# A change to a kernel

A Trainium2 kernel in raw Bass. Each change is traced through the code before it is run; then its result is given, and at the end why.

## The inputs

The reference program's inputs, by name, type and shape:

~~~text
x: float32 [3125, 64]
src: int32 [53125]
dst: int32 [53125]
edge_attr_8: float32 [53125, 8]
L0_gnn_Wq: float32 [64, 64]
L0_gnn_bq: float32 [64]
L0_gnn_Wk: float32 [64, 64]
L0_gnn_bk: float32 [64]
L0_gnn_Wv: float32 [64, 64]
L0_gnn_bv: float32 [64]
L0_gnn_Wo: float32 [64, 64]
L0_gnn_bo: float32 [64]
L1_gnn_W_P_w: float32 [64, 128]
L1_gnn_W_P_b: float32 [128]
L1_gnn_W_pos: float32 [1, 128]
L1_gnn_qT: float32 [2, 128, 128]
L1_gnn_kT: float32 [2, 128, 128]
L1_gnn_vT: float32 [2, 128, 128]
L1_gnn_ln_scale: float32 [2, 128]
L1_gnn_ln_bias: float32 [2, 128]
L1_gnn_inv_w: float32 [128, 64]
L1_gnn_inv_b: float32 [64]
~~~

## The kernel

This version passes the check below. Parts that the changes do not touch are left out, as marked.

~~~python
# ... lines 1 to 3 stand in the diff
P = 128
N = 3125
E = 53125
D0, H0 = 64, 8
DM, H1 = 128, 4
LAYERS = 2
NB = -(-N // P)
NPAD = NB * P
TG = 4
SLOTS = 4
RING = 10
HI = 32
W0P = 2 + H0
VW0 = 96
PB = 512 // VW0
NP = -(-NB // PB)
BIG = 1.0e38
CB = 4
EC = -(-E // P)
TAIL = E - (EC - 1) * P
# ... lines 24 to 30 stand in the diff
FAR = -1000
CLAMPED = "the vector engine clamps the block numbers to the last block"
PC = EC // 4
STEPS = 3
# ... lines 35 to 45 stand in the diff
    per, first = 4 * (2 * NB + 1) // STEPS // 4, 4 * NG // 4
    at = lambda n: min(CG, max(0, (n - per) * CG // (first - per - 3)))
    return range(at(g), at(g + 1))
assert turned_groups(NG - 1).stop == CG
assert all(m // (PC // EG) < (g + 1) * STEPS // (2 * NB + 1) for g in range(NG) for m in turned_groups(g))
def build(nc, x, src, dst, edge_attr, wq, bq, wk, bk, wv, bv, wo, bo, wp, wpb, wpos, qT, kT, vT,
          ln_scale, ln_bias, inv_w, inv_b, out):
    f32, i32, f16, bf16 = mybir.dt.float32, mybir.dt.int32, mybir.dt.float16, mybir.dt.bfloat16
    ALU = mybir.AluOpType
    ACT = mybir.ActivationFunctionType
    AX = mybir.AxisListType
    ds = bass.ds
    ctx = ExitStack()
    with ctx:
        def sb(name, shape, dt=f32):
# ... lines 61 to 63 left out
        def sem(name):
            return ctx.enter_context(nc.semaphore(name))
        def sems(name, n):
            return [sem(f"{name}{k}") for k in range(n)]
        sorted_d = dram("sorted_d", [P * T, W0P])
        segT0_d = dram("segT0_d", [T, P], bf16)
        segT1_d = dram("segT1_d", [T, P], bf16)
        kv0_d = dram("kv0_d", [NPAD, 2 * D0])
        kv1_d = [dram(f"kv1_{l}_d", [NPAD, 2 * DM]) for l in range(LAYERS)]
        ident = sb("ident", [P, P])
        ident16 = sb("ident16", [P, P], f16)
# ... lines 75 to 77 left out
        after = sb("after", [P, P])
        iota = sb("iota", [P, P])
        iota16 = sb("iota16", [P, P], f16)
        ones16 = sb("ones16", [P, P], f16)
        node = sb("node", [P, 1])
        S0 = sb("S0", [P, T, W0P])
        rows0 = sb("rows0", [P, EC], i32)
# ... lines 85 to 89 left out
        span0 = sb("span0", [1, HI], i32)
        lane1 = sb("lane1", [P, EC], f16)
        low1 = sb("low1", [P, EC], f16)
        high1 = sb("high1", [P, EC], f16)
        back1 = sb("back1", [P, EC])
# ... lines 95 to 98 left out
        def taker(tensor, taken):
            at = [taken]
            def take(*shape, dt=f32):
                size = 1
                for n in shape:
                    size *= n
                words = size if dt in (f32, i32) else -(-size // 2)
                ap = tensor[:, at[0]:at[0] + words]
                at[0] += words
                if dt is not f32:
                    ap = ap.bitcast(dt)[:, 0:size]
                if len(shape) == 2:
                    ap = ap.rearrange("p (a b) -> p a b", a=shape[0])
                if len(shape) == 3:
                    ap = ap.rearrange("p (a b c) -> p a b c", a=shape[0], b=shape[1])
                return ap
            return take
        take = taker(arena, 18944)
        src1, dst1 = take(EC, dt=i32), take(EC, dt=i32)
        digit_i = take(EC, dt=i32)
        khi, klo = take(EC, dt=f16), take(EC, dt=f16)
        keyc = take(EC)
# ... lines 121 to 137 stand in the diff
        ge0 = take(T)[0:HI]
        step0 = take(NP - 1, T)[32:33]
        attr = work[:, P:P + EC * H0].rearrange("p (a b) -> p a b", a=EC)
        kvst = attr.rearrange("p a b -> p (a b)")[:, 0:NB * 2 * D0].rearrange("p (a b) -> p a b", a=NB)
        take = taker(arena, 0)
        hs_early, sq_early = take(NB, D0), take(NB, D0)
        take = taker(arena, FREE * TG * D0)
        blk_f = take(EC, dt=f16)
        tot1, cnt1, end1, base1, ge1 = take(NB), take(NB), take(NB), take(NB), take(T)[0:NB]
        cnt1_i = take(NB, dt=i32)
        sel1, endp1 = take(NB)[0:NB], take(2)[0:NB, 0:1]
        word_i = take(EC, dt=i32)
        A1 = take(NB, EC, dt=f16)
        M1 = take(NB, PC)
        place1 = take(EC, dt=i32)
        place_f = take(EC)
# ... lines 154 to 157 left out
        take = taker(arena, 0)
        emb = take(NB, DM)
        res = take(NB, DM)
        embT = take(2, CB * P)
        dev = take(2, CB, DM)
# ... lines 163 to 166 left out
        take = taker(work, 0)
# ... lines 168 to 171 left out
        take = taker(work, 2 * TG * P)
        bwd = take(H0 + 1, T + 2)
        bwd_flat = bwd.rearrange("p a b -> p (a b)")
        take = taker(work, 2 * TG * P + 4 * BC * P // 2 + 2 * TG * DM)
        vw0 = take(2, TG, VW0)
        take = taker(work, 2 * TG * P + 4 * BC * P // 2 + 2 * TG * DM)
        lanes = take(2 * INV, EG, P, dt=f16)
# ... lines 179 to 195 left out
        hT = kv_flat[0:D0 + 2, 0:NPAD]
        near = SLOTS * TG * 2 * D0
        kv_near = kv_flat[:, 0:near].rearrange("p (a b c) -> p a b c", a=SLOTS, b=TG)
        take = taker(kv_flat, near)
        stairs = take(INV, EG, T, dt=f16)
# ... lines 201 to 205 left out
        take = taker(chunks, 0)
# ... lines 207 to 216 left out
        PS = ctx.enter_context(nc.psum_tensor("PS", [P, 8 * 512], f32))
        banks = [PS[:, n * 512:(n + 1) * 512] for n in range(8)]
# ... lines 219 to 226 left out
        s_oh = sem("s_oh")
        s_ohu = sem("s_ohu")
        s_scan = sem("s_scan")
        s_tiles = sem("s_tiles")
        s_starts = sem("s_starts")
        s_seed = sem("s_seed")
        s_look0 = sem("s_look0")
        s_ge0 = sem("s_ge0")
        s_blk0 = sem("s_blk0")
        s_span = sem("s_span")
        s_at = sem("s_at")
        s_ats = sem("s_ats")
        s_diag = sem("s_diag")
        s_bc = sem("s_bc")
        s_look = sem("s_look")
# ... lines 242 to 248 stand in the diff
        s_sc0 = sem("s_sc0")
# ... lines 250 to 255 stand in the diff
        s_scan1 = sem("s_scan1")
        s_place1 = sem("s_place1")
        s_ge1 = sem("s_ge1")
        s_blk1 = sem("s_blk1")
        s_row1 = sem("s_row1")
        s_lane1 = sem("s_lane1")
        s_stair = sem("s_stair")
        s_turn1 = sem("s_turn1")
        s_x = sem("s_x")
        s_w = sem("s_w")
        s_zero = sem("s_zero")
        s_var = sem("s_var")
        s_std = sem("s_std")
        s_hn = sem("s_hn")
# ... lines 270 to 327 left out
        s_yT = sem("s_yT")
        s_fin = sem("s_fin")
        s_add = sem("s_add")
        s_kv0 = sems("s_kv0_", SLOTS)
        s_kv1 = sems("s_kv1_", RING)
        s_segb0 = sems("s_segb0_", 4)
        s_segb1 = sems("s_segb1_", 4)
        vcount = [0]
        def vstep(ins):
            vcount[0] += 1
            ins.then_inc(s_v, 1)
            nc.vector.wait_ge(s_v, vcount[0])
        def since(eng, semaphore, value):
            if value > 0:
# ... lines 342 to 350 stand in the diff
        COUNTS, BEFORE = banks[7][:, 0:NB], banks[7][:, 32:32 + NB]
        BLOCKS1 = banks[7][:, 0:T]
        def loads_sync(sp):
            most = (EC - 1) * P
            sp.wait_ge(s_tail, 1)
            for to, at in ((src1, src), (dst1, dst)):
                sp.dma_start(to[:, 0:EC - 1], at[0:most].rearrange("(p t) -> p t", p=P)).then_inc(s_ends, 16)
                sp.dma_start(to[0:TAIL, EC - 1:EC], at[most:E].rearrange("(p t) -> p t", t=1)
                             ).then_inc(s_ends, 16)
            load_x(sp)
            sp.dma_start(attr[:, 0:EC - 1, :], edge_attr[0:most].rearrange("(p t) h -> p t h", p=P)
                         ).then_inc(s_attr, 16)
            sp.dma_start(attr[0:TAIL, EC - 1, :], edge_attr[most:E]).then_inc(s_attr, 16)
            load_weights(sp)
            sp.wait_ge(s_pat, 1)
            sp.dma_start(sorted_d.rearrange("(p t) w -> p t w", p=P), S0[:, :, :]).then_inc(s_fill, 16)
# ... lines 367 to 381 stand in the diff
            vstep(nc.vector.tensor_copy(khi, digit_i))
            vstep(nc.vector.tensor_scalar(digit_i, dst1, P - 1, None, ALU.bitwise_and))
            vstep(nc.vector.tensor_copy(klo, digit_i))
            nc.vector.tensor_scalar(keyc, dst1, -2048.0, None, ALU.add).then_inc(s_key, 1)
        def payload_vector(dve):
            dve.wait_ge(s_key, 1)
            dve.wait_ge(s_fill, 16)
            nc.vector.tensor_scalar(S0[:, 0:EC, 0:1], dst1.unsqueeze(2), 1.0, None, ALU.add)
            nc.vector.tensor_copy(S0[:, 0:EC, 1:2].bitcast(i32), src1.unsqueeze(2)).then_inc(s_pay, 1)
        def sort_vector(dve):
            for g in range(NEG):
                since(dve, s_ohu, g - 1)
                onehots(g, g % 2)
            payload_vector(dve)
            dve.wait_ge(s_ohu, NEG)
            vstep(nc.vector.tensor_copy(cnt, H))
            vstep(nc.vector.tensor_tensor_scan(incl, ones[0:HI, :], cnt, 0.0, ALU.mult, ALU.add))
            nc.vector.tensor_tensor(seed, incl, cnt, ALU.subtract).then_inc(s_seed, 1)
            vstep(nc.vector.tensor_scalar(tiles_i, incl[:, P - 1:P], float(P - 1), None, ALU.add))
            vstep(nc.vector.tensor_scalar(tiles_i, tiles_i, 7, None, ALU.logical_shift_right))
# ... lines 402 to 417 stand in the diff
                    onehots(g + 1, 1 - b)
                for j in range(EG):
                    c = g * EG + j
                    u, k = c // 2, c % 2
                    if k == 0:
                        since(dve, s_first, u - 1)
                        dve.wait_ge(s_bc, u + 1)
                    nc.vector.scalar_tensor_tensor(
                        scr[:, u % 2, k, 0:(k + 1) * P], KEYS[u % 2][:, 0:(k + 1) * P], keyc[:, c:c + 1],
                        ones_below[:, (1 - k) * P:2 * P], ALU.is_equal, ALU.mult,
# ... lines 428 to 457 stand in the diff
            vstep(nc.vector.tensor_scalar(blk_bc, BLOCKS0, float(NB - 1), None, ALU.min))
            nc.vector.tensor_copy(blk0, blk_bc[0:1, :])
            for k in range(NP - 1):
                done = nc.vector.tensor_scalar(step0[:, k, :], blk_bc[32:33, :], float(PB * (k + 1)), float(512 - PB * VW0),
                                               ALU.is_ge, ALU.mult)
            vstep(done)
            for k in range(1, NP - 1):
                vstep(nc.vector.tensor_tensor(step0[:, 0, :], step0[:, 0, :], step0[:, k, :], ALU.add))
            vstep(nc.vector.scalar_tensor_tensor(off0, blk_bc[32:33, :], float(VW0), step0[:, 0, :], ALU.mult,
                                                 ALU.add))
            nc.vector.tensor_copy(span0[:, :], SPAN).then_inc(s_span, 1)
            vstep(nc.vector.tensor_scalar(blk_bc, blk_bc, float(P), 1.0, ALU.mult, ALU.add))
        def sort_tensor(pe):
            nc.tensor.matmul(H, zeros16[:, 0:HI], zeros16, start=True, stop=True, skip_group_check=True)
            def count(b, j):
                return nc.tensor.matmul(H, A16[:, b, j, :], B16[:, b, j, :], start=False,
                                        stop=True, skip_group_check=True)
            for g in range(NEG):
                pe.wait_ge(s_oh, g + 1)
# ... lines 477 to 480 left out
            nc.tensor.matmul(H, ident[0:HI, 0:HI], seed, start=True, stop=True,
                             skip_group_check=True).then_inc(s_h, 1)
            pe.wait_ge(s_tiles, 1)
            nc.tensor.matmul(STARTS, above[0:HI, 0:HI], tiles_f, start=True, stop=True).then_inc(s_starts, 1)
            def transposes(g, b):
                pe.wait_ge(s_oh, NEG + g + 1)
                since(pe, s_ats, g)
                for j in range(EG):
                    done = nc.tensor.transpose(ATP[:, j, :], A16[:, b, j, :], ident16[:, :])
                done.then_inc(s_at, 1)
            pe.wait_ge(s_look0, 1)
            nc.tensor.matmul(SPAN, look[:, 1:2], ident[0:HI, 0:HI], start=True, stop=True)
            pe.wait_ge(s_ge0, 1)
            nc.tensor.matmul(BLOCKS0, ones[0:HI, :], ge0, start=True, stop=True).then_inc(s_blk0, 1)
# ... lines 495 to 504 stand in the diff
                    pe.wait_ge(s_hs, u + 1)
                    count(b, 2 * k)
                    count(b, 2 * k + 1).then_inc(s_h, 1)
                    pe.wait_ge(s_diag, u + 1)
                    since(pe, s_first, u - 1)
                    at = (2 * u) % (2 * EG)
# ... lines 511 to 526 stand in the diff
            nc.scalar.copy(S0[:, 0:EC - 1, 2:W0P], attr[:, 0:EC - 1, :])
            nc.scalar.copy(S0[0:TAIL, EC - 1, 2:W0P], attr[0:TAIL, EC - 1, :]).then_inc(s_paya, 1)
            act.wait_ge(s_paya, 1)
        def sort_scalar(act):
            act.wait_ge(s_key, 1)
            def diagonals(u):
                for c in (2 * u, 2 * u + 1):
                    done = nc.scalar.activation(diag[:, c % (2 * EG), :], ident16[:, :], ACT.Copy,
                                                scale=keyc[:, c:c + 1])
# ... lines 536 to 546 stand in the diff
            transposed(0, 0)
            for g in range(NEG):
                for k in range(EG // 2):
                    u = g * (EG // 2) + k
                    if u + 1 < EC // 2:
                        since(act, s_look, u)
                        table(u + 2, (u + 1) % 2)
                    if g + 1 < NEG:
                        since(act, s_bc, u - 1)
                        diagonals(u + EG // 2)
                if g + 1 < NEG:
# ... lines 558 to 564 stand in the diff
                    in_=S0[0:n, c, :], in_offset=None).then_inc(s_sc0, 16)
        def scatters_gpsimd(gp):
            gp.wait_ge(s_fill, 16)
            gp.wait_ge(s_pay, 1)
            gp.wait_ge(s_paya, 1)
            for q in range(NQ):
                scatter0_gpsimd(gp, q)
        def group_vector(dve):
            vstep(nc.vector.tensor_scalar(word_i, src1, 7, None, ALU.logical_shift_right))
            vstep(nc.vector.tensor_copy(blk_f, word_i))
            vstep(nc.vector.tensor_scalar(word_i, src1, P - 1, None, ALU.bitwise_and))
            vstep(nc.vector.scalar_tensor_tensor(place_f, dst1, float(P), word_i, ALU.mult, ALU.add))
            vstep(nc.vector.tensor_scalar(back1[:, :], src1, float(NPAD), None, ALU.is_lt))
            vstep(nc.vector.scalar_tensor_tensor(place1, place_f, 1.0, back1[:, :], ALU.add, ALU.mult))
            vstep(nc.vector.tensor_scalar(word_i, place1, LOW - 1, None, ALU.bitwise_and))
# ... lines 580 to 583 left out
            for b in range(NB):
                done = nc.vector.tensor_scalar(A1[:, b, :], blk_f, float(b), None, ALU.is_equal, ALU.add,
# ... lines 586 to 588 left out
            vstep(nc.vector.tensor_scalar(cnt1_i, COUNTS, float(P - 1), None, ALU.add))
# ... lines 590 to 592 left out
            vstep(nc.vector.tensor_tensor(base1, end1, cnt1, ALU.subtract))
            vstep(nc.vector.scalar_tensor_tensor(base1, base1, float(P), BEFORE, ALU.mult, ALU.add))
# ... lines 595 to 599 left out
            vstep(nc.vector.tensor_scalar(blk1, BLOCKS1[64:65, :], float(NB - 1), None, ALU.min))
        def group_step(dve, k, n):
            cols = slice(k * PC, (k + 1) * PC)
            if n < NB:
                if n == 0:
                    since(dve, s_row1, k)
                    if k == 0:
                        dve.wait_ge(s_tot1, 1)
                nc.vector.tensor_tensor_scan(M1[:, n, :], ones1, A1[:, n, cols], base1[:, n:n + 1],
                                             ALU.mult, ALU.add).then_inc(s_scan1, 1)
            elif n < 2 * NB:
# ... lines 611 to 614 left out
                nc.vector.tensor_tensor(M1[:, b, :], M1[:, b, :], A1[:, b, cols], ALU.mult).then_inc(s_place1, 1)
            else:
                dve.wait_ge(s_place1, (k + 1) * NB)
                vstep(nc.vector.tensor_reduce(place_f[:, cols], M1.rearrange("p b t -> p t b"), AX.X, ALU.add))
                vstep(nc.vector.tensor_copy(place1[:, cols], place_f[:, cols]))
                vstep(nc.vector.tensor_scalar(digit1, place1[:, cols], 7, None, ALU.logical_shift_right))
                nc.vector.tensor_scalar(back1[:, cols], digit1, -1.0, 0.5, ALU.mult, ALU.add)
                vstep(nc.vector.tensor_scalar(word_i[:, cols], place1[:, cols], P - 1, None, ALU.bitwise_and))
                nc.vector.tensor_copy(lane1[:, cols], word_i[:, cols]).then_inc(s_row1, 1)
                dve.wait_ge(s_row1, k + 1)
        def lanes_vector(dve, m):
            s = 2 * (m % INV)
            since(dve, s_turn1, m - INV + 1)
            for j in range(EG):
                c = m * EG + j
                for n, word in enumerate((low1, high1)):
                    done = nc.vector.tensor_scalar(lanes[:, s + n, j, :], iota16[:, :], lane1[:, c:c + 1],
                                                   word[:, c:c + 1], ALU.is_equal, ALU.mult)
            done.then_inc(s_lane1, 1)
        def stairs_scalar(act, m):
            act.wait_ge(s_row1, m * EG // PC + 1)
            since(act, s_turn1, m - INV + 1)
# ... lines 637 to 641 left out
        def turn_tensor(pe, m):
# ... lines 643 to 645 left out
            for j in range(EG):
                c = m * EG + j
                for n in range(2):
                    done = nc.tensor.matmul(STAIRS[n], lanes[:, s + n, j, :], stairs[:, m % INV, j, :], start=c == 0,
                                            stop=c == EC - 1)
            done.then_inc(s_turn1, 1)
        def turned_vector(dve):
# ... lines 653 to 661 left out
            for n in range(2):
                nc.vector.tensor_tensor(words[n][:, 0:1], sums[n][:, 0:1], sums[n][:, T - 1:T], ALU.add)
                done = nc.vector.tensor_tensor(words[n][:, 1:T], sums[n][:, 1:T], sums[n][:, 0:T - 1], ALU.subtract)
            vstep(done)
            vstep(nc.vector.scalar_tensor_tensor(word, words[1], float(LOW), words[0], ALU.mult, ALU.add))
            vstep(nc.vector.tensor_scalar(none, word, 0.0, float(FAR), ALU.is_equal, ALU.mult))
            vstep(nc.vector.tensor_scalar(word, word, 0.5, -1.0, ALU.mult, ALU.add))
            vstep(nc.vector.tensor_scalar(word_n, word, 0.0, None, ALU.max))
            vstep(nc.vector.tensor_scalar(S1[:, :, 0:1], word_n.unsqueeze(2), P - 1, None, ALU.bitwise_and))
            vstep(nc.vector.tensor_tensor(S1[:, :, 0:1], S1[:, :, 0:1], none.unsqueeze(2), ALU.add))
            nc.vector.tensor_scalar(S1[:, :, 1:2], word_n.unsqueeze(2), 7, None,
# ... lines 673 to 686 left out
        def constants_gpsimd(gp):
            kw = dict(allow_small_or_imprecise_dtypes=True)
            nc.gpsimd.memset(src1[:, EC - 1:EC], NPAD)
            nc.gpsimd.memset(dst1[:, EC - 1:EC], NPAD).then_inc(s_tail, 1)
# ... lines 691 to 693 left out
            nc.gpsimd.iota(iota16[:, :], [[1, P]], base=0, channel_multiplier=0, **kw)
            nc.gpsimd.iota(iota_t, [[1, T]], base=0, channel_multiplier=0, **kw).then_inc(s_const, 1)
            nc.gpsimd.memset(eps[:, :], 1e-6).then_inc(s_zero, 1)
            gstep(nc.gpsimd.memset(S0[:, :, :], 0.0))
            nc.gpsimd.memset(S0[:, :, 0:1], float(FAR)).then_inc(s_pat, 1)
        def constants_vector(dve):
# ... lines 700 to 703 left out
            nc.vector.tensor_scalar(ident[:, :], diff, 0.0, None, ALU.is_equal)
            nc.vector.tensor_scalar(ident16[:, :], diff, 0.0, None, ALU.is_equal)
            nc.vector.tensor_scalar(below[:, :], diff, 0.0, None, ALU.is_lt)
            nc.vector.tensor_scalar(after[:, :], diff, 1.0, None, ALU.is_equal)
            nc.vector.tensor_scalar(node[:, :], diff[:, 0:1], -1.0, None, ALU.mult)
            nc.vector.tensor_scalar(above[:, :], diff, 0.0, None, ALU.is_gt).then_inc(s_mask, 1)
            dve.wait_ge(s_mask, 1)
        def load_weights(sp):
# ... lines 712 to 716 left out
            for n, (m, v) in enumerate(((wq, bq), (wk, bk), (wv, bv))):
# ... lines 718 to 724 left out
            for l in range(LAYERS):
                for n, m in enumerate((qT, kT, vT)):
# ... lines 727 to 734 left out
        def load_x(sp):
# ... lines 736 to 738 left out
            sp.dma_start(xs[0:N - full, NB - 1, :], x[full:N]).then_inc(s_x, 16)
        def norm_vector(dve, n, dev_h, dev_sq):
# ... lines 741 to 744 left out
            vstep(nc.vector.tensor_tensor(dev_h, xs[:, :, :],
                                          mean[:, :].unsqueeze(2).to_broadcast([P, NB, D0]), ALU.subtract))
# ... lines 747 to 750 left out
            vstep(nc.vector.reciprocal(var[:, :], var[:, :]))
            vstep(nc.vector.tensor_tensor(dev_h, dev_h,
                                          var[:, :].unsqueeze(2).to_broadcast([P, NB, D0]), ALU.mult))
# ... lines 754 to 757 left out
        def turned_scalar(act, n):
            for c, own in OWN:
                act.wait_ge(s_tp, n * C + c + 1)
                nc.scalar.copy(hT[0:D0, c * CB * P:(own[-1] + 1) * P],
                               banks[c][0:D0, 0:len(own) * P]).then_inc(s_ts, 1)
        def turned_tensor(pe, n, rows_h):
            pe.wait_ge(s_hn, n + 1)
            for c, own in OWN:
                for b in own:
                    done = nc.tensor.transpose(banks[c][0:D0, (b % CB) * P:(b % CB + 1) * P], rows_h[:, b, :],
# ... lines 768 to 770 left out
        def project0_tensor(pe):
            pe.wait_ge(s_w, wcount[0])
            for b in range(NB):
                since(pe, s_pjs, b - 3)
                nc.tensor.matmul(banks[b % 4][:, 0:3 * D0], hT[0:D0 + 1, b * P:(b + 1) * P], W0[:, :], start=True,
                                 stop=True).then_inc(s_pj, 1)
        def project0_scalar(act):
            for b in range(NB):
                act.wait_ge(s_pj, b + 1)
                nc.scalar.copy(q0[:, b, :], banks[b % 4][:, 0:D0])
                nc.scalar.copy(kvst[:, b, :], banks[b % 4][:, D0:3 * D0]).then_inc(s_pjs, 1)
        def tables0_sync(sp):
            for c, own in OWN:
                sp.wait_ge(s_pjs, own[-1] + 1)
                sp.dma_start(kv0_d[own[0] * P:(own[-1] + 1) * P].rearrange("(b p) c -> p b c", p=P),
# ... lines 786 to 793 stand in the diff
                    t = g * TG + j
                    gp.indirect_dma_start(
                        out=kv_near[:, g % SLOTS, j, :], out_offset=None, in_=kv0_d,
# ... lines 797 to 802 stand in the diff
            dve.wait_ge(s_seg0, 1)
            vstep(nc.vector.tensor_tensor(gate0[:, 1:T], nodes[:, 1:T], nodes[:, 0:T - 1], ALU.is_equal))
            nc.vector.memset(gate0[:, 0:1], -BIG)
            nc.vector.memset(gate0[:, T:T + 1], -BIG)
            nc.vector.tensor_scalar(gate0[:, 1:T], gate0[:, 1:T], 2 * BIG, -BIG, ALU.mult, ALU.add).then_inc(s_gate, 1)
            dve.wait_ge(s_t0, 1)
            nc.vector.tensor_copy(segT, banks[7][0:T // 4, :].rearrange("p (a e) -> p a e", a=4)).then_inc(s_t0s, 1)
        def seg_tensor(pe, seg, ready, turned):
            pe.wait_ge(ready, 1)
            n = T // 4
            for a in range(4):
                done = nc.tensor.transpose(banks[7][0:n, a * P:(a + 1) * P], seg[:, a * n:(a + 1) * n],
                                           ident[:, :])
            done.then_inc(turned, 1)
# ... lines 817 to 820 left out
        def spread0_sync(sp):
            for u in range(T // BC):
                since(sp, s_RT0, (u - 3) * (BC // TG))
                sp.dma_start(segb[:, u % 4, :], segT0_d[u * BC:(u + 1) * BC, :].rearrange("t e -> (t e)")
                             .partition_broadcast(P)).then_inc(s_segb0[u % 4], 16)
        def a_vector(dve):
            def one_hot_t(g):
                u = g // (BC // TG)
                dve.wait_ge(s_segb0[u % 4], 16 * (u // 4 + 1))
                since(dve, s_qe0, g - 1)
                at = (g % (BC // TG)) * TG * P
                nc.vector.tensor_scalar(RT[:, g % 2, :], segb[:, u % 4, at:at + TG * P], node[:, 0:1], None,
                                        ALU.is_equal).then_inc(s_RT0, 1)
# ... lines 834 to 836 left out
            for g in range(NG):
# ... lines 838 to 841 left out
                since(dve, s_red0, g - 1)
# ... lines 843 to 846 left out
                since(dve, s_lg0, g - 1)
# ... lines 848 to 851 left out
                at = S0[:, g * TG:(g + 1) * TG, 2:W0P]
                nc.vector.scalar_tensor_tensor(
                    at, red[:, g % 2, :].rearrange("p (j h) -> p j h", j=TG), (D0 // H0) ** -0.5, at,
# ... lines 855 to 859 left out
        def load_tensor(table, g, most):
# ... lines 861 to 864 left out
        def a_tensor(pe):
            table = q0[:, :, :].rearrange("p b c -> p (b c)")
            for g in range(NG):
                blocks = load_tensor(blk0, g, NB - 1)
                pe.wait_ge(s_RT0, g + 1)
                since(pe, s_prod0, g - 1)
                for j in range(TG):
                    done = nc.tensor.matmul(banks[g % 2][:, j * D0:(j + 1) * D0], RT[:, g % 2, j * P:(j + 1) * P],
                                            table[:, ds(blocks[j] * D0, D0)], start=True, stop=True)
# ... lines 874 to 878 left out
        def a_scalar(act):
            for g in range(NG):
                act.wait_ge(s_kv0[g % SLOTS], 16 * TG * (g // SLOTS + 1))
                nc.scalar.copy(values[:, g * TG:(g + 1) * TG, :], kv_near[:, g % SLOTS, :, D0:2 * D0]).then_inc(s_vc, 1)
                for m in turned_groups(g):
                    stairs_scalar(act, m)
        LGT = S0[:, :, 2:W0P].rearrange("p t h -> p h t")
# ... lines 886 to 897 left out
        def max_vector(dve):
# ... lines 899 to 904 left out
            nodes = S0[:, :, 0:1].rearrange("p t w -> p w t")
# ... lines 906 to 915 left out
            vstep(nc.vector.tensor_tensor(whole, chunk_f[:, H0, :], chunk_b[:, H0, :], ALU.is_equal))
            vstep(nc.vector.tensor_scalar(whole, whole, 2 * BIG, -BIG, ALU.mult, ALU.add))
            nc.vector.tensor_copy(whole_h, whole.unsqueeze(1).to_broadcast([P, H0, NB]))
            dve.wait_ge(s_line, 1)
            vstep(nc.vector.tensor_tensor(meets, chunk_b[:, H0, :], banks[6][:, 0:NB], ALU.is_equal))
            vstep(nc.vector.tensor_scalar(meets, meets, 2 * BIG, -BIG, ALU.mult, ALU.add))
            nc.vector.tensor_copy(meets_h, meets.unsqueeze(1).to_broadcast([P, H0, NB])).then_inc(s_link, 1)
# ... lines 923 to 943 left out
            for b in range(NB):
                at = fwd[:, 0:H0, ds(places0[b] + 1, 1)]
                vstep(nc.vector.tensor_tensor(at, at, into[:, 0, :, b:b + 1], ALU.max))
                at = bwd[:, 0:H0, ds(places0[b + 1], 1)]
                vstep(nc.vector.tensor_tensor(at, at, into[:, 1, :, b:b + 1], ALU.max))
# ... lines 949 to 951 left out
            nc.vector.tensor_tensor(LGT, LGT, fwd[:, 0:H0, 1:T + 1], ALU.subtract).then_inc(s_shift, 1)
        def max_tensor(pe):
# ... lines 954 to 956 left out
            def turn(bank, pair):
                for n, rows_h in enumerate(pair):
# ... lines 959 to 972 left out
        def max_scalar(act):
            for n in range(2):
                act.wait_ge(s_turn, n + 1)
                nc.scalar.copy(lines[:, 2 * n:2 * n + 2, :, :],
# ... lines 977 to 979 left out
            at = S0[:, :, 2:W0P]
            nc.scalar.activation(at, at, ACT.Exp).then_inc(s_ex, 1)
            act.wait_ge(s_ex, 1)
        def b_vector(dve):
            dve.wait_ge(s_ex, 1)
            vstep(nc.vector.memset(vw0[:, :, :, D0 + H0:VW0], 0.0))
            for g in range(NG):
                since(dve, s_sum0, g - SLOTS + 1)
                for j in range(TG):
                    t = g * TG + j
                    done = nc.vector.tensor_scalar(R[:, g % SLOTS, j, :], iota[:, :], seg0[:, t:t + 1], None,
                                                   ALU.is_equal)
                done.then_inc(s_R0, 1)
                since(dve, s_sum0, g - 1)
                nc.vector.tensor_tensor(
                    vw0[:, g % 2, :, 0:D0].rearrange("p j (h d) -> p j h d", h=H0),
                    values[:, g * TG:(g + 1) * TG, :].rearrange("p j (h d) -> p j h d", h=H0),
                    S0[:, g * TG:(g + 1) * TG, 2:W0P].unsqueeze(3).to_broadcast([P, TG, H0, D0 // H0]),
                    ALU.mult).then_inc(s_vw0, 1)
        def b_scalar(act):
            for g in range(NG):
                since(act, s_sum0, g - 1)
                nc.scalar.copy(vw0[:, g % 2, :, D0:D0 + H0], S0[:, g * TG:(g + 1) * TG, 2:W0P]).then_inc(s_wb, 1)
# ... lines 1003 to 1015 left out
        def out0_vector(dve):
# ... lines 1017 to 1022 left out
            vstep(nc.vector.reciprocal(flat, flat))
            for sums, lo, hi in PARTS:
                done = nc.vector.tensor_tensor(
                    hs[:, lo:hi, :].rearrange("p b (h d) -> p b h d", h=H0),
                    sums[:, :, 0:D0].rearrange("p b (h d) -> p b h d", h=H0),
                    rden[:, lo:hi, :].unsqueeze(3).to_broadcast([P, hi - lo, H0, D0 // H0]), ALU.mult)
# ... lines 1029 to 1064 left out
        def embed_tensor(pe):
            for c, own in OWN:
                w = len(own) * P
                lo = c * CB * P
                since(pe, s_eTs, c - 1)
                nc.tensor.matmul(banks[c % 2][:, 0:w], Wp[:, :], hT[:, lo:lo + w], start=True,
                                 stop=True).then_inc(s_eT, 1)
                since(pe, s_en, c - 1)
                for b in own:
                    done = nc.tensor.matmul(banks[2 + c % 2][:, (b % CB) * DM:(b % CB + 1) * DM],
# ... lines 1075 to 1077 left out
        def project1_tensor(pe, l, c, own):
            pe.wait_ge(s_eTs, l * C + c + 1)
            for b in own:
                n = l * NB + b
                since(pe, s_qkv, n - 1)
                nc.tensor.matmul(banks[6 + n % 2][:, 0:3 * DM],
                                 embT[:, c % 2, (b % CB) * P:(b % CB + 1) * P],
                                 W1[:, l, :, :].rearrange("p a n -> p (a n)"), start=True,
                                 stop=True).then_inc(s_pq, 1)
        def project1_scalar(act, l, c, own):
            for b in own:
                n = l * NB + b
                act.wait_ge(s_pq, n + 1)
                nc.scalar.copy(qkv[:, b, :], banks[6 + n % 2][:, 0:3 * DM]).then_inc(s_qkv, 1)
        def embed_scalar(act):
            for c, own in OWN:
# ... lines 1094 to 1097 left out
                nc.scalar.copy(embT[:, c % 2, 0:w], banks[c % 2][:, 0:w]).then_inc(s_eTs, 1)
# ... lines 1099 to 1114 left out
        def gather1_gpsimd(gp, l):
            if l == 0:
                gp.wait_ge(s_S1, 1)
            gp.wait_ge(s_tab1, 16 * C * (l + 1))
            for g in range(NG):
                n = l * NG + g
                s = n % RING
                since(gp, s_vw1, n - RING + 1)
                for j in range(TG):
                    t = g * TG + j
                    gp.indirect_dma_start(
                        out=ring[s][:, j, :], out_offset=None, in_=kv1_d[l],
                        in_offset=bass.IndirectOffsetOnAxis(ap=S1[:, t, 1:2], axis=0)).then_inc(s_kv1[s], 16)
        def c_vector(dve, l):
            def one_hot_t(g):
# ... lines 1130 to 1133 left out
                since(dve, s_qe1, n - 1)
                at = (g % (BC // TG)) * TG * P
                nc.vector.tensor_scalar(RT[:, g % 2, :], segb[:, (n // (BC // TG)) % 4, at:at + TG * P],
                                        node[:, 0:1], None, ALU.is_equal).then_inc(s_RT1, 1)
            def logits(g):
# ... lines 1139 to 1146 left out
                since(dve, s_exp1, n - 1)
# ... lines 1148 to 1153 left out
            def weigh(g):
# ... lines 1155 to 1157 left out
                since(dve, s_sum1, n - 2)
                nc.vector.tensor_tensor(
                    vw[:, n % 3, :, :].rearrange("p j (h d) -> p j h d", h=H1),
                    ring[s][:, :, DM:2 * DM].rearrange("p j (h d) -> p j h d", h=H1),
                    wts[:, n % 3, :, :].unsqueeze(3).to_broadcast([P, TG, H1, DM // H1]),
# ... lines 1163 to 1171 left out
        def c_scalar(act, l):
            def one_hot(g):
                n = l * NG + g
                s = n % SLOTS
                since(act, s_sum1, n - SLOTS + 1)
# ... lines 1177 to 1187 left out
            for g in range(NG):
# ... lines 1189 to 1192 left out
                since(act, s_sum1, n - 2)
                nc.scalar.activation(wts[:, n % 3, :, :].rearrange("p j h -> p (j h)"),
                                     red[:, g % 2, 0:TG * H1], ACT.Exp).then_inc(s_exp1, 1)
        def c_tensor(pe, l):
            blocks = [None] * 3
            def load(g):
                _, blocks[g % 3] = nc.values_load_multi_w_load_instructions(
                    blk1[:, g * TG:(g + 1) * TG], min_val=0, max_val=NB - 1, engines=[mybir.EngineType.PE],
                    skip_runtime_bounds_check_because=CLAMPED)
            def expand(g):
                n = l * NG + g
                pe.wait_ge(s_RT1, n + 1)
                since(pe, s_prod1, n)
                table = qkv.rearrange("p b c -> p (b c)")
                for j in range(TG):
                    done = nc.tensor.matmul(banks[7][:, j * DM:(j + 1) * DM], RT[:, g % 2, j * P:(j + 1) * P],
                                            table[:, ds(blocks[g % 3][j] * (3 * DM), DM)], start=True, stop=True)
                done.then_inc(s_qe1, 1)
            def sums(g):
# ... lines 1212 to 1215 left out
                for j in range(TG):
                    nc.tensor.matmul(PS[:, ds(blocks[g % 3][j] * DM, DM)], R[:, s, j, :], vw[:, n % 3, j, :],
                                     start=False, stop=True, skip_group_check=True)
                    done = nc.tensor.matmul(PS[:, ds(blocks[g % 3][j] * H1 + NB * DM, H1)], R[:, s, j, :],
# ... lines 1220 to 1230 left out
        def post_vector(dve, l):
            last = l == LAYERS - 1
            def residual(i, c, own):
                lo, hi = own[0], own[-1] + 1
                nc.vector.tensor_tensor(
                    res[:, lo:hi, :].rearrange("p b (h d) -> p b h d", h=H1),
                    NUM[:, lo:hi, :].rearrange("p b (h d) -> p b h d", h=H1),
                    rden1_h[:, lo:hi, :].unsqueeze(3).to_broadcast([P, hi - lo, H1, DM // H1]),
# ... lines 1239 to 1243 left out
                vstep(nc.vector.tensor_tensor(res[:, lo:hi, :], res[:, lo:hi, :],
                                              mean[:, lo:hi].unsqueeze(2).to_broadcast([P, hi - lo, DM]),
                                              ALU.subtract))
# ... lines 1247 to 1250 left out
            def norm(i, c, own):
                lo, hi = own[0], own[-1] + 1
                dve.wait_ge(s_std1, l * C + i + 1)
                vstep(nc.vector.reciprocal(var[:, lo:hi], var[:, lo:hi]))
                nc.vector.tensor_tensor(res[:, lo:hi, :], res[:, lo:hi, :],
                                        var[:, lo:hi].unsqueeze(2).to_broadcast([P, hi - lo, DM]),
# ... lines 1257 to 1265 left out
            vstep(nc.vector.reciprocal(rden1, rden1))
            for t in range(C + 2):
                for lag, fn in enumerate((residual, norm, output)):
                    if 0 <= t - lag < C and (last or fn is not output):
                        fn(t - lag, *FIRST[t - lag])
            if not last:
                for c, own in OWN:
# ... lines 1273 to 1275 left out
                    vstep(nc.vector.tensor_tensor(emb[:, lo:hi, :], res[:, lo:hi, :],
                                                  lns_bc[:, :].unsqueeze(1).to_broadcast(to), ALU.mult))
                    vstep(nc.vector.tensor_tensor(emb[:, lo:hi, :], emb[:, lo:hi, :],
                                                  lnb_bc[:, :].unsqueeze(1).to_broadcast(to), ALU.add))
        def post_scalar(act, l):
# ... lines 1281 to 1285 left out
            def features(i, c, own):
# ... lines 1287 to 1296 left out
                if l < LAYERS - 1:
                    before = sum(len(FIRST[m][1]) for m in range(i))
                    for m, b in enumerate(own):
                        n = (l + 1) * NB + before + m
                        act.wait_ge(s_pq, n + 1)
                        nc.scalar.copy(qkv[:, b, :], banks[6 + n % 2][:, 0:3 * DM]).then_inc(s_qkv, 1)
# ... lines 1303 to 1307 left out
        def post_tensor(pe, l):
            for i, (c, own) in enumerate(FIRST):
                pe.wait_ge(s_y, l * C + i + 1)
                pe.wait_ge(s_num, l * C + i + 1)
                for b in own:
                    done = nc.tensor.transpose(banks[c][:, (b % CB) * P:(b % CB + 1) * P], res[:, b, :],
# ... lines 1314 to 1316 left out
                if l < LAYERS - 1:
                    before = sum(len(FIRST[m][1]) for m in range(i))
                    for m, b in enumerate(own):
                        n = (l + 1) * NB + before + m
                        since(pe, s_qkv, n - 1)
                        nc.tensor.matmul(banks[6 + n % 2][:, 0:3 * DM],
                                         embT[:, i % 2, (b % CB) * P:(b % CB + 1) * P],
                                         W1[:, l + 1, :, :].rearrange("p a n -> p (a n)"), start=True,
                                         stop=True).then_inc(s_pq, 1)
                else:
                    since(pe, s_add, i - 1)
                    for b in own:
                        done = nc.tensor.matmul(banks[6 + i % 2][:, (b % CB) * D0:(b % CB + 1) * D0],
                                                embT[:, i % 2, (b % CB) * P:(b % CB + 1) * P], invw[:, :],
# ... lines 1331 to 1334 left out
        def _(sp):
# ... lines 1336 to 1346 left out
            for i, (c, own) in enumerate(FIRST):
                sp.wait_ge(s_add, i + 1)
                lo, hi = own[0] * P, min((own[-1] + 1) * P, N)
# ... lines 1350 to 1356 left out
        def _(gp):
            constants_gpsimd(gp)
            scatters_gpsimd(gp)
            gather0_gpsimd(gp)
            for l in range(LAYERS):
                gather1_gpsimd(gp, l)
        @block.vector
        def _(dve):
# ... lines 1365 to 1377 left out
            nc.vector.tensor_tensor(xs[:, :, :], xs[:, :, :], invb[:, :].unsqueeze(1).to_broadcast([P, NB, D0]),
# ... lines 1379 to 1429 left out
def kernel(**inputs):
    import numpy as _np
    import concourse.bacc as _bacc
    from concourse import mybir as _mybir
    from concourse.bass_utils import run_bass_kernel_spmd as _run
# ... lines 1435 to 1440 left out
    args.append(nc.dram_tensor("out_0_dram", (N, D0), _mybir.dt.from_np(_np.dtype("float32")),
# ... lines 1442 to 1445 left out
~~~

## The check

Each version is built for the chip and then run in the instruction-level simulator with its race detector on. The run must end, and the outputs must be finite and agree with the reference within bounds. A version can fail by a data race, a semaphore race, a deadlock, NaN or inf, wrong values, a read of memory that it has not written, or a refusal by the build. The simulator fills memory that was never written with NaN and refuses most reads of bytes that still belong to an earlier tile.

## Change 1, to the kernel above

~~~diff
--- before.py
+++ after.py
@@ -1,3 +1,4 @@
+import itertools
 from contextlib import ExitStack
 import concourse.bass as bass
 from concourse import mybir
@@ -24,7 +25,9 @@
 EG = 4
 NEG = EC // EG
 QUAD = 4
-NQ = NEG // QUAD
+SIZES = [1, 3] + [QUAD] * 24 + [3, 1]
+ENDS = list(itertools.accumulate(SIZES))
+NQ = len(SIZES)
 T = 440
 NG = T // TG
 BC = 8
@@ -35,11 +38,12 @@
 CG = EC // EG
 INV = 2
 FREE = 68
+HEAD = 8
 LOW = 2048
 C = -(-NB // CB)
 OWN = [(c, range(c * CB, min(c * CB + CB, NB))) for c in range(C)]
 FIRST = [OWN[C - 1]] + OWN[:C - 1]
-assert NB % CB == 1 and N % P and EC % (EG * QUAD) == 0 and NPAD - N < P
+assert NB % CB == 1 and N % P and ENDS[-1] == NEG and NPAD - N < P
 assert T * P + P > E + NB * (P - 1) and T % BC == 0 and BC % TG == 0
 assert EC % 4 == 0 and PC % EG == 0 and T * (LOW - 1) < 1 << 24 and NPAD * P < LOW * LOW and T <= 512
 def turned_groups(g):
@@ -121,17 +125,16 @@
         A16 = take(2, EG, HI, dt=f16)
         B16 = take(2, EG, P, dt=f16)
         AT = take(2, EG, P)[0:HI]
-        AT16 = take(2, EG, P, dt=f16)[0:HI]
         diag = take(2 * EG, P, dt=f16)
         zeros16 = take(P, dt=f16)
-        Hs = take(2, P)[0:HI]
+        Hs = take(2, P + 2)[0:HI]
+        more = take(2 * QUAD * EG * 2).rearrange("p (q c k) -> p q c k", q=2, k=2)
         scr, scr2 = take(2, 2, 2 * P), take(2, 2, P)
         rank, first = take(QUAD, EG), take(QUAD, EG)
         place, ratio, lane, over = (take(QUAD * EG) for _ in range(4))
         lane_i = take(QUAD * EG, dt=i32)
         cnt, incl, seed = take(P)[0:HI], take(P)[0:HI], take(P)[0:HI]
         look = take(4)[0:HI]
-        look16 = take(2, dt=f16)[0:HI]
         per_lane = take(QUAD * EG)
         tiles_i = take(2, dt=i32)[0:HI, 0:1]
         tiles_f, ends0 = (take(1)[0:HI] for _ in range(2))
@@ -242,7 +245,6 @@
         s_first = sem("s_first")
         s_h = sem("s_h")
         s_hs = sem("s_hs")
-        s_more = sem("s_more")
         s_row = sem("s_row")
         s_pay = sem("s_pay")
         s_paya = sem("s_paya")
@@ -250,6 +252,7 @@
         s_pat = sem("s_pat")
         s_fill = sem("s_fill")
         s_S = sem("s_S")
+        s_head = sem("s_head")
         s_seg0 = sem("s_seg0")
         s_tot1 = sem("s_tot1")
         s_cnt1 = sem("s_cnt1")
@@ -342,9 +345,8 @@
                 eng.wait_ge(semaphore, value)
         H = banks[0][0:HI, 0:P]
         KEYS = [banks[2 + n][:, 0:2 * P] for n in range(2)]
-        LOOK = [banks[4 + n][:, 0:2 * P] for n in range(2)]
+        LOOK = [banks[4 + n][:, 0:2 * (P + 2)].rearrange("p (j e) -> p j e", j=2) for n in range(2)]
         ATP = banks[6].bitcast(f16)[0:HI, 0:EG * P].rearrange("p (j e) -> p j e", j=EG)
-        MORE = [banks[n][:, 0:QUAD * EG * 2].rearrange("p (c k) -> p c k", k=2) for n in (1, 7)]
         STARTS = banks[7][0:HI, 0:1]
         BLOCKS0 = banks[7][:, 0:T]
         SPAN = banks[6][0:1, 0:HI]
@@ -367,15 +369,18 @@
         def sorted_sync(sp):
             sp.wait_ge(s_sc0, 16 * EC)
             sp.wait_ge(s_tab0, 16 * C)
-            sp.dma_start(S0[:, :, :], sorted_d.rearrange("(p t) w -> p t w", p=P)).then_inc(s_S, 16)
+            rows = sorted_d.rearrange("(p t) w -> p t w", p=P)
+            sp.dma_start(S0[:, 0:HEAD * TG, :], rows[:, 0:HEAD * TG, :]).then_inc(s_head, 16)
+            sp.dma_start(S0[:, HEAD * TG:T, :], rows[:, HEAD * TG:T, :]).then_inc(s_S, 16)
         iota_h = iota16[:, 0:HI].unsqueeze(1).to_broadcast([P, EG, HI])
-        iota_l = iota16[:, :].unsqueeze(1).to_broadcast([P, EG, P])
         def onehots(g, b):
             cols = slice(g * EG, g * EG + EG)
             nc.vector.tensor_tensor(A16[:, b, :, :], iota_h, khi[:, cols].unsqueeze(2).to_broadcast([P, EG, HI]),
                                     ALU.is_equal)
-            nc.vector.tensor_tensor(B16[:, b, :, :], iota_l, klo[:, cols].unsqueeze(2).to_broadcast([P, EG, P]),
-                                    ALU.is_equal).then_inc(s_oh, 1)
+            for j in range(EG):
+                done = nc.vector.tensor_scalar(B16[:, b, j, :], iota16[:, :], klo[:, g * EG + j:g * EG + j + 1], None,
+                                               ALU.is_equal)
+            done.then_inc(s_oh, 1)
         def keys_vector(dve):
             dve.wait_ge(s_ends, 64)
             vstep(nc.vector.tensor_scalar(digit_i, dst1, 7, None, ALU.logical_shift_right))
@@ -402,16 +407,19 @@
             nc.vector.tensor_copy(tiles_f, tiles_i).then_inc(s_tiles, 1)
             onehots(0, 0)
             dve.wait_ge(s_tiles, 1)
-            nc.vector.tensor_scalar(look16[:, 0:1], tiles_f, 1.0, None, ALU.max)
+            for n in range(2):
+                nc.vector.tensor_scalar(Hs[:, n, P:P + 1], tiles_f, 1.0, None, ALU.max)
             dve.wait_ge(s_starts, 1)
-            nc.vector.tensor_copy(look16[:, 1:2], STARTS)
+            for n in range(2):
+                nc.vector.tensor_copy(Hs[:, n, P + 1:P + 2], STARTS)
             vstep(nc.vector.tensor_copy(look[:, 1:2], STARTS))
             nc.vector.tensor_tensor(ends0, look[:, 1:2], tiles_f, ALU.add).then_inc(s_look0, 1)
             dve.wait_ge(s_look0, 1)
             nc.vector.tensor_scalar(ge0, iota_t[0:HI, :], ends0, None, ALU.is_ge).then_inc(s_ge0, 1)
             tables0_vector(dve)
             for g in range(NEG):
-                b, q, s = g % 2, g // QUAD, g % QUAD
+                q = next(n for n, end in enumerate(ENDS) if g < end)
+                b, s = g % 2, g - ENDS[q] + SIZES[q]
                 if g + 1 < NEG:
                     dve.wait_ge(s_h, g * (EG // 2) + 1)
                     since(dve, s_first, g * (EG // 2))
@@ -428,30 +436,31 @@
                         accum_out=rank[:, s, j:j + 1])
                     if k == 0:
                         dve.wait_ge(s_look, u + 1)
-                    done = nc.vector.scalar_tensor_tensor(
-                        scr2[:, u % 2, k, :], LOOK[u % 2][:, k * P:(k + 1) * P], 1.0, B16[:, b, j, :], ALU.mult, ALU.mult,
+                    nc.vector.scalar_tensor_tensor(
+                        scr2[:, u % 2, k, :], LOOK[u % 2][:, k, 0:P], 1.0, B16[:, b, j, :], ALU.mult, ALU.mult,
                         accum_out=first[:, s, j:j + 1])
                     if k == 1:
-                        done.then_inc(s_first, 1)
-                if s == QUAD - 1:
+                        nc.vector.tensor_copy(more[:, q % 2, s * EG + j - 1:s * EG + j + 1, :],
+                                              LOOK[u % 2][:, :, P:P + 2]).then_inc(s_first, 1)
+                if g + 1 == ENDS[q]:
                     rows_vector(dve, q)
         def rows_vector(dve, q):
-            more = MORE[q % 2]
-            dve.wait_ge(s_first, (q + 1) * QUAD * EG // 2)
-            dve.wait_ge(s_more, q + 1)
-            vstep(nc.vector.tensor_tensor(place, rank.rearrange("p a b -> p (a b)"),
-                                          first.rearrange("p a b -> p (a b)"), ALU.add))
-            vstep(nc.vector.reciprocal(per_lane, more[:, :, 0]))
-            vstep(nc.vector.scalar_tensor_tensor(ratio, place, 0.5, per_lane, ALU.add, ALU.mult))
-            vstep(nc.vector.tensor_copy(lane_i, ratio))
-            vstep(nc.vector.tensor_copy(lane, lane_i))
-            vstep(nc.vector.tensor_tensor(over, lane, ratio, ALU.is_gt))
-            vstep(nc.vector.tensor_tensor(lane, lane, over, ALU.subtract))
-            vstep(nc.vector.scalar_tensor_tensor(over, lane, 1.0, more[:, :, 0], ALU.mult, ALU.mult))
-            vstep(nc.vector.scalar_tensor_tensor(lane, lane, float(T), over, ALU.mult, ALU.subtract))
-            vstep(nc.vector.tensor_tensor(lane, lane, more[:, :, 1], ALU.add))
-            nc.vector.tensor_tensor(rows0[:, q * QUAD * EG:(q + 1) * QUAD * EG], lane, place,
-                                    ALU.add).then_inc(s_row, 1)
+            n, last = SIZES[q] * EG, ENDS[q] * EG
+            counts, starts = more[:, q % 2, 0:n, 0], more[:, q % 2, 0:n, 1]
+            at, share, ln, ov, recip = place[:, 0:n], ratio[:, 0:n], lane[:, 0:n], over[:, 0:n], per_lane[:, 0:n]
+            dve.wait_ge(s_first, last // 2)
+            vstep(nc.vector.tensor_tensor(at, rank.rearrange("p a b -> p (a b)")[:, 0:n],
+                                          first.rearrange("p a b -> p (a b)")[:, 0:n], ALU.add))
+            vstep(nc.vector.reciprocal(recip, counts))
+            vstep(nc.vector.scalar_tensor_tensor(share, at, 0.5, recip, ALU.add, ALU.mult))
+            vstep(nc.vector.tensor_copy(lane_i[:, 0:n], share))
+            vstep(nc.vector.tensor_copy(ln, lane_i[:, 0:n]))
+            vstep(nc.vector.tensor_tensor(ov, ln, share, ALU.is_gt))
+            vstep(nc.vector.tensor_tensor(ln, ln, ov, ALU.subtract))
+            vstep(nc.vector.scalar_tensor_tensor(ov, ln, 1.0, counts, ALU.mult, ALU.mult))
+            vstep(nc.vector.scalar_tensor_tensor(ln, ln, float(T), ov, ALU.mult, ALU.subtract))
+            vstep(nc.vector.tensor_tensor(ln, ln, starts, ALU.add))
+            nc.vector.tensor_tensor(rows0[:, last - n:last], ln, at, ALU.add).then_inc(s_row, 1)
             dve.wait_ge(s_row, q + 1)
         def tables0_vector(dve):
             dve.wait_ge(s_blk0, 1)
@@ -495,10 +504,8 @@
             pe.wait_ge(s_span, 1)
             transposes(0, 0)
             for g in range(NEG):
-                b, q, s = g % 2, g // QUAD, g % QUAD
+                b = g % 2
                 pe.wait_ge(s_ats, g + 1)
-                if s == 0:
-                    since(pe, s_row, q - 1)
                 for k in range(EG // 2):
                     u = g * (EG // 2) + k
                     n = u % 2
@@ -511,16 +518,11 @@
                     nc.tensor.matmul(KEYS[n], ones16[:, :], diag[:, at:at + 2, :].rearrange("p a e -> p (a e)"),
                                      start=True, stop=True).then_inc(s_bc, 1)
                     for j in range(2):
-                        done = nc.tensor.matmul(LOOK[n][:, j * P:(j + 1) * P], AT[:, b, 2 * k + j, :], Hs[:, n, :],
+                        done = nc.tensor.matmul(LOOK[n][:, j, :], AT[:, b, 2 * k + j, :], Hs[:, n, :],
                                                 start=True, stop=True)
                     done.then_inc(s_look, 1)
-                    for j in range(2 * k, 2 * k + 2):
-                        more = nc.tensor.matmul(MORE[q % 2][:, s * EG + j, :], AT16[:, b, j, :], look16[:, 0:2],
-                                                start=True, stop=True)
                     if g + 1 < NEG and k == 0:
                         transposes(g + 1, 1 - b)
-                if s == QUAD - 1:
-                    more.then_inc(s_more, 1)
         def payload_scalar(act):
             act.wait_ge(s_attr, 32)
             act.wait_ge(s_fill, 16)
@@ -536,11 +538,10 @@
                 done.then_inc(s_diag, 1)
             def transposed(g, b):
                 act.wait_ge(s_at, g + 1)
-                nc.scalar.copy(AT16[:, b, :, :], ATP)
                 nc.scalar.copy(AT[:, b, :, :], ATP).then_inc(s_ats, 1)
             def table(n, slot):
                 act.wait_ge(s_h, n)
-                nc.scalar.copy(Hs[:, slot, :], H).then_inc(s_hs, 1)
+                nc.scalar.copy(Hs[:, slot, 0:P], H).then_inc(s_hs, 1)
             for u in range(EG // 2):
                 diagonals(u)
             table(1, 0)
@@ -558,7 +559,7 @@
                     transposed(g + 1, 1 - g % 2)
         def scatter0_gpsimd(gp, q):
             gp.wait_ge(s_row, q + 1)
-            for c in range(q * QUAD * EG, (q + 1) * QUAD * EG):
+            for c in range((ENDS[q] - SIZES[q]) * EG, ENDS[q] * EG):
                 n = P if c < EC - 1 else TAIL
                 gp.indirect_dma_start(
                     out=sorted_d, out_offset=bass.IndirectOffsetOnAxis(ap=rows0[0:n, c:c + 1], axis=0),
@@ -786,8 +787,10 @@
                              kvst[:, own[0]:own[-1] + 1, :]).then_inc(s_tab0, 16)
         def gather0_gpsimd(gp):
             gp.wait_ge(s_tab0, 16 * C)
-            gp.wait_ge(s_S, 16)
+            gp.wait_ge(s_head, 16)
             for g in range(NG):
+                if g == HEAD:
+                    gp.wait_ge(s_S, 16)
                 since(gp, s_prod0, g - SLOTS + 1)
                 since(gp, s_vc, g - SLOTS + 1)
                 for j in range(TG):
@@ -797,6 +800,7 @@
                         in_offset=bass.IndirectOffsetOnAxis(ap=S0[:, t, 1:2].bitcast(i32), axis=0)
                     ).then_inc(s_kv0[g % SLOTS], 16)
         def seg0_vector(dve):
+            dve.wait_ge(s_head, 16)
             dve.wait_ge(s_S, 16)
             nodes = S0[:, :, 0:1].rearrange("p t w -> p (t w)")
             nc.vector.tensor_tensor(seg0[:, :], nodes, blk_bc, ALU.subtract).then_inc(s_seg0, 1)
~~~

### Trace

1. Hunks in order.
   - `SIZES`, `ENDS` and `NQ` replace fixed quads, and the assert changes.
   - `HEAD = 8`.
   - Arena: `AT16` and `look16` go, `Hs` becomes `take(2, P + 2)`, and `more` arrives in SBUF.
   - `s_more` goes, `s_head` arrives.
   - `LOOK` becomes 2 x 130 columns of banks 4 and 5. `MORE` (banks 1 and 7) goes.
   - The load of `S0` splits into two DMAs on `s_head` and `s_S`.
   - `onehots` writes `B16` by four `tensor_scalar`.
   - Look columns go into `Hs[:, n, P:P + 2]`.
   - The sort loop copies `LOOK` to `more`. `rows_vector` takes variable widths.
   - PE loses the MORE matmuls and the `s_row` wait. ACT loses the `AT16` copy.
   - Scatter, gather and `seg0_vector` follow the new groups and semaphores.

2. Group arithmetic. EC = 416, NEG = 104, and 1 + 3 + 96 + 3 + 1 = 104, so the assert holds with NQ = 28.
   - g = 0: q = 0, s = 0 - 1 + 1 = 0.
   - g = 1..3: q = 1, s = 0..2.
   - g = 4: q = 2, s = 4 - 8 + 4 = 0.
   - g = 100: q = 26, s = 0. g = 103: q = 27, s = 0.
   - `rows0[:, last - n:last]` gives 0:4, 4:16, 16:32 and finally 412:416.
   - `scatter0_gpsimd` uses the same ends, so 416 scatters are issued and `16 * EC` is still reached.

3. Arena layout. After `keyc` the sort region shrinks by 512 + 1 words and grows by 4 + 64, a net 445 words fewer, so nothing overruns. The shift changes what lies under the group phase: `A1` runs from 18624 to 23824, `M1` to 26424, `place1` and `place_f` to 27256. Could these hit bytes still in use?
   - `Hs`, `AT` and `diag` are read by PE. DVE has waited on `s_look` and `s_bc` for the last u = 207.
   - `step0` (now 26084 to 27844) was consumed early on DVE itself.
   - `dst1` and `src1` are read into `place1` before `A1` is filled.
   None of these overlaps is live when the group phase writes.

4. `onehots`. `klo[:, g * EG + j:...]` is an f16 [P, 1] scalar, as `lane1[:, c:c + 1]` already is in `lanes_vector` with the same `iota16`. The Trainium skill's page on DVE scalar operands allows a pointer scalar at its own dtype, fp16 included. Values to 127 compare exactly. `done` is the fourth write, and VectorE is a strict FIFO queue. `A16` and `B16` reuse keeps `dve.wait_ge(s_h, g * (EG // 2) + 1)` and `since(dve, s_first, ...)`.

5. `Hs` has two writers: ACT fills `Hs[:, slot, 0:P]`, DVE fills columns 128 and 129 of both slots once. The bytes are disjoint. Could PE read columns 128..129 unwritten? DVE order is: two writes of max(tiles, 1), the wait on `s_starts`, two copies of `STARTS`, the stepped copy to `look`, then `ends0` with `then_inc(s_look0, 1)`. PE runs `pe.wait_ge(s_look0, 1)` before SPAN, hence before any LOOK matmul. For columns 0..127 it waits `s_hs >= u + 1`. Every byte of the 130-column operand has a writer ahead of it.

6. LOOK matmuls. Output is [128, 130], lhsT is `AT[:, b, 2k + j, :]` at [32, 128], rhs is [32, 130]. Two outputs fill 260 of 512 columns, one bank. The operands are both fp32; tile counts and starts below 440 are exact against a one-hot.
   At u, PE rewrites `LOOK[u % 2]` after `since(pe, s_first, u - 1)`, so the readers of u - 2 must be finished. The increment sits on the copy into `more`, the last of the LOOK readers for that u. For u = 2, `s_first >= 1` means the copy of u = 0 has ended.

7. `more`. For j = 1 slots 0:2 of the group are written, for j = 3 slots 2:4; `LOOK[:, :, P:P + 2]` is [P, 2, 2], matching. The copy has one PSUM input, which VectorE may read. `rows_vector` waits `s_first >= last // 2`: 2 for q = 0, 8 for q = 1, 16 for q = 2, 208 at the end, exactly the pairs up to ENDS. This also covers `rank` and `first`. Counts are at least 1, so the reciprocal is finite. The next q rewrites `rank` after `dve.wait_ge(s_row, q + 1)`.

8. Waits removed with MORE. PE's `since(pe, s_row, q - 1)` guarded banks 1 and 7, which PE no longer writes here. DVE's wait on `s_more` covered PE's trailing MORE matmuls; the last PE instruction of the last group is now a LOOK matmul with `s_look`. `BLOCKS0` in bank 7 was read on DVE before `s_span`, which PE waits on. On ACT, could `AT[1 - b]` be rewritten under PE? Before `transposed(g + 1, ...)`, u = 2g + 1 has waited `s_look >= 2g + 1`, covering both pairs of g - 1 (count 2g). The `AT16` readers after `s_look` no longer exist. Its last pair has u = 207 and skips that branch.

9. Split load. The first DMA writes `S0` columns 0..31, the second 32..439. Each has its own semaphore with one increment of 16, so completion order between them is immaterial. Both follow `s_sc0 >= 16 * EC`, so scatters have finished reading `S0` and writing `sorted_d`. Gathers of g = 0..7 read t = 0..31 after `s_head`; g = 8 reads t = 32 after `s_S`. `seg0_vector` waits both before reading all columns.

10. Does the earlier gather start hit something? It writes `kv_near`, which overlaps `hT`; `gp.wait_ge(s_tab0, 16 * C)` remains, and the tables are stored after `s_pjs`, so projection has read `hT`. `stairs` starts at word 2048, beyond `kv_near`. ACT's copies into `values` need `s_kv0`, hence also follow `s_tab0`, past the normalisation that used `hs_early`; the layout line defining `values` is left out. Gather g = 4 waits on `s_prod0`, whose chain needs `s_S` from SP; SP does not wait on those gathers, so no cycle forms.

11. Other users of the removed names or of `s_S` would be in unseen lines; the printed ones have none left.

12. No fault is found. The riskiest new access is PE's read of `Hs[:, n, P:P + 2]`, closed by `pe.wait_ge(s_look0, 1)`; next is the early gather from `S0`, closed by `gp.wait_ge(s_head, 16)` with `if g == HEAD`. The forecast is that the version passes.

Verdict before the run: it passes the check (chance of passing: 88 in 100).

### Result

The version passed the check. It also gave the right result on a Trainium2 chip.

## Why change 1 passed

A near version failed with a data race:

~~~text
PsumBankConflict: PSUM bank conflict (core 0): Activation READ(PS) and the earlier DVE READ(PS) both use PSUM bank 4, partitions 0-31, and nothing orders them: the earlier instruction is DVE instruction #575 and engine Activation is only synchronized with DVE instructions through #565.
[cut]
~~~

From that version to this one (the hunks that bear on the fault; 3 others are left out):

~~~diff
--- before.py
+++ after.py
@@ -438,9 +437,10 @@
                     if k == 0:
                         dve.wait_ge(s_look, u + 1)
-                    done = nc.vector.scalar_tensor_tensor(
+                    nc.vector.scalar_tensor_tensor(
                         scr2[:, u % 2, k, :], LOOK[u % 2][:, k, 0:P], 1.0, B16[:, b, j, :], ALU.mult, ALU.mult,
                         accum_out=first[:, s, j:j + 1])
                     if k == 1:
-                        done.then_inc(s_first, 1)
+                        nc.vector.tensor_copy(more[:, q % 2, s * EG + j - 1:s * EG + j + 1, :],
+                                              LOOK[u % 2][:, :, P:P + 2]).then_inc(s_first, 1)
                 if g + 1 == ENDS[q]:
                     rows_vector(dve, q)
@@ -545,10 +543,4 @@
                 act.wait_ge(s_h, n)
                 nc.scalar.copy(Hs[:, slot, 0:P], H).then_inc(s_hs, 1)
-            def blocks(u):
-                q = next(n for n, end in enumerate(ENDS) if 2 * u < end * EG)
-                c = 2 * u - (ENDS[q] - SIZES[q]) * EG
-                act.wait_ge(s_look, u + 1)
-                since(act, s_row, q - 1)
-                nc.scalar.copy(more[:, q % 2, c:c + 2, :], LOOK[u % 2][:, :, P:P + 2]).then_inc(s_more, 1)
             for u in range(EG // 2):
                 diagonals(u)
@@ -558,7 +550,6 @@
                 for k in range(EG // 2):
                     u = g * (EG // 2) + k
-                    if u > 0:
-                        blocks(u - 1)
                     if u + 1 < EC // 2:
+                        since(act, s_look, u)
                         table(u + 2, (u + 1) % 2)
                     if g + 1 < NEG:
@@ -567,5 +558,4 @@
                 if g + 1 < NEG:
                     transposed(g + 1, 1 - g % 2)
-            blocks(EC // 2 - 1)
         def scatter0_gpsimd(gp, q):
             gp.wait_ge(s_row, q + 1)
~~~

The place most easily broken is the read of `LOOK`, in banks 4 and 5. Each bank now holds two first-row tables, each followed by its two columns of counts and starts. Here one engine reads them all: the DVE runs two `scalar_tensor_tensor` reads per u, then `nc.vector.tensor_copy(more[...], LOOK[u % 2][:, :, P:P + 2]).then_inc(s_first, 1)`. PE rewrites that bank only after `since(pe, s_first, u - 1)`, so the copy, last in the DVE's queue, closes the bank for all readers.

In the near version the copy was on ACT: `blocks(u)` waited only on `s_look` and `s_row`, as the DVE reads waited on `s_look`. Both were released by the same PE increment, with nothing between them. The message names ACT READ against DVE READ on bank 4. That is likely the `blocks` copy of an even u against a `scr2` read; it does not name the operands, and knows DVE order only through #565 against #575.

Disjoint columns do not help. The deciding rule is on the Trainium skill's PSUM page: two engines may not access one bank and quadrant at once, reads against reads included. The message agrees. With `blocks` gone, `since(act, s_look, u)` keeps the wait ACT needs before rewriting `Hs` and `AT`. The near version on a chip: not run.

The trace in hindsight. The forecast was right. Steps 6 and 7 decided it: the increment of `s_first` sits on the copy, and every reader of `LOOK` is on the DVE. The trace did not put the question of two engines reading one bank, and named `Hs[:, n, P:P + 2]` as the riskiest access instead. The arena sums (445 words fewer, `A1` 18624 to 23824, `step0` 26084 to 27844) and the counts 2, 8, 16 and 208 recount correctly. The `values` layout in step 10, SP's order there, and the unseen users in step 11 rested on left-out lines; the pass shows no fault from them.

To carry over. When results of different consumers are packed into one PSUM bank, list which engine reads each column range: two engines released by the same semaphore, with nothing between them to order them, conflict in one bank and quadrant even on disjoint columns and even if both only read.
